# A change to a kernel

A Trainium2 kernel in raw Bass. Each change is traced through the code before it is run; then its result is given, and at the end why.

## The inputs

From the reference program:

~~~python
kernel_name = 'mk_adaln_attn_ffn_d2_seqx_r8_88fc5b'
~~~

The reference program's inputs, by name, type and shape:

~~~text
x: float32 [32, 32, 128]
itok_B_0_8: int32 [32]
itok_B_2_61: int32 [32]
itok_B_0_2: int32 [32]
L0_cond_W1: float32 [10, 128, 32]
L0_cond_b1: float32 [10, 32]
L0_cond_W2: float32 [10, 32, 128]
L0_cond_b2: float32 [10, 128]
L0_cond_gamma: float32 [10, 128]
L0_cond_beta: float32 [10, 128]
L0_attn_Wq: float32 [128, 128]
L0_attn_bq: float32 [128]
L0_attn_Wk: float32 [128, 128]
L0_attn_bk: float32 [128]
L0_attn_Wv: float32 [128, 128]
L0_attn_bv: float32 [128]
L0_attn_Wo: float32 [128, 128]
L0_attn_bo: float32 [128]
L0_cond2_weight: float32 [64, 128, 128]
L0_cond2_bias: float32 [64, 128]
L0_ffn_W1: float32 [128, 512]
L0_ffn_b1: float32 [512]
L0_ffn_A1: float32 [3, 128, 8]
L0_ffn_B1: float32 [3, 8, 512]
L0_ffn_R1: float32 [128, 3]
L0_ffn_W2: float32 [512, 128]
L0_ffn_b2: float32 [128]
L0_ffn_A2: float32 [3, 512, 8]
L0_ffn_B2: float32 [3, 8, 128]
L0_ffn_R2: float32 [512, 3]
L1_cond_expert_wi: float32 [4, 128, 512]
L1_cond_expert_wo: float32 [4, 512, 128]
L1_cond_share_wi: float32 [3, 128, 512]
L1_cond_share_wo: float32 [3, 512, 128]
L1_cond_gate_vecs: float32 [3, 4]
L1_cond_gate_w1: float32 [512, 128]
L1_cond_gate_w2: float32 [128, 4]
L1_attn_Wq: float32 [8, 128, 128]
L1_attn_bq: float32 [8, 128]
L1_attn_Wk: float32 [8, 128, 128]
L1_attn_bk: float32 [8, 128]
L1_attn_Wv: float32 [8, 128, 128]
L1_attn_bv: float32 [8, 128]
L1_attn_Wo: float32 [8, 128, 128]
L1_attn_bo: float32 [8, 128]
L1_attn_ln1_s: float32 [8, 128]
L1_attn_ln1_b: float32 [8, 128]
L1_attn_W1: float32 [8, 128, 512]
L1_attn_b1: float32 [8, 512]
L1_attn_W2: float32 [8, 512, 128]
L1_attn_b2: float32 [8, 128]
L1_attn_ln2_s: float32 [8, 128]
L1_attn_ln2_b: float32 [8, 128]
L1_cond2_wi: float32 [5, 128, 512]
L1_cond2_wo: float32 [5, 512, 128]
L1_cond2_swi: float32 [2, 128, 512]
L1_cond2_swo: float32 [2, 512, 128]
L1_cond2_g1: float32 [384, 128]
L1_cond2_g2: float32 [128, 3]
L1_ffn_q_node_w: float32 [15, 128]
L1_ffn_q_node_b: float32 [15]
L1_ffn_q_w1: float32 [16, 128, 64]
L1_ffn_q_b1: float32 [16, 64]
L1_ffn_q_w2: float32 [16, 64, 128]
L1_ffn_q_b2: float32 [16, 128]
L1_ffn_k_node_w: float32 [15, 128]
L1_ffn_k_node_b: float32 [15]
L1_ffn_k_w1: float32 [16, 128, 64]
L1_ffn_k_b1: float32 [16, 64]
L1_ffn_k_w2: float32 [16, 64, 128]
L1_ffn_k_b2: float32 [16, 128]
L1_ffn_v_node_w: float32 [15, 128]
L1_ffn_v_node_b: float32 [15]
L1_ffn_v_w1: float32 [16, 128, 64]
L1_ffn_v_b1: float32 [16, 64]
L1_ffn_v_w2: float32 [16, 64, 128]
L1_ffn_v_b2: float32 [16, 128]
~~~

## The kernel

This version passes the check below. Parts that the changes do not touch are left out, as marked.

~~~python
from contextlib import ExitStack
import numpy as np
import concourse.bass as bass
from concourse import mybir
F32 = mybir.dt.float32
BF16 = mybir.dt.bfloat16
I32 = mybir.dt.int32
ALU = mybir.AluOpType
ACT = mybir.ActivationFunctionType
AX_X = mybir.AxisListType.X
P = 128
B, S, D = 32, 32, 128
HALVES = (0, 1)
HB = B // 2
HT = HB * S
TILES = HT // P
BANKS = 4
LANGS, ADIM = 10, 32
LCH = -(-LANGS * ADIM // P)
HEADS, HD = 16, 8
QUAD = 32
HPQ = QUAD // HD
HG = HEADS // HPQ
GB = 4
NG = HB // GB
CATS = 64
FF = 512
FC = FF // P
ME, MR = 3, 8
MER = ME * MR
L1E, L1S = 4, 3
TYPES = 3
L2S = 2
LAYERS = 8
TREES, LEAVES, LEAFW = 3, 16, 64
NODES = LEAVES - 1
LFC = LEAVES * LEAFW // P
EPS_COND = 1e-5
EPS_ATTN = 1e-6
EPS_LN = 1e-6
LV = 7 + FC
V_BQ, V_BK, V_BV, V_S1, V_B1, V_S2, V_B2, V_FF = range(8)
R_LEAF = LV * LAYERS
R_ADAPT = 0
R_L0Q, R_L0K, R_L0V = LCH, LCH + 1, LCH + 2
R_END0 = R_L0V + 1
WARM = (16, 22, 8, 0, 0, 12)
FFN_BANK = (0, 2, 1, 0)
K_IOTA, K_LANG, K_HEAD, K_LEAF, K_SLOT, K_BAND = 0, 1, 4, 8, 16, 18
K_IDENT, K_ROPEQ, K_ROPEK, K_VMASK = 32, 32 + P, 32 + 2 * P, 32 + 3 * P
K_END = 32 + 4 * P
def shape_constants():
    k = np.zeros((P, K_END), np.float32)
    p = np.arange(P)
    k[:, K_IOTA] = p
    for c in range(LCH):
        k[:, K_LANG + c] = c * (P // ADIM) + p // ADIM
    for j in range(HPQ):
        k[:, K_HEAD + j] = (p % QUAD) // HD == j
# ... lines 60 to 78 left out
class Chain:
    def __init__(self, eng, sem):
        self.eng, self.sem, self.n, self.base = eng, sem, 0, None
    def step(self, ins):
        ins.then_inc(self.sem, 1)
        self.n += 1
    def sync(self):
        self.eng.wait_ge(self.sem, self.n if self.base is None else self.base + self.n)
    def link(self, ins):
        self.step(ins)
        self.sync()
    def mark(self, ins):
        self.step(ins)
        return self.n
    def after(self, place):
        self.eng.wait_ge(self.sem, place if self.base is None else self.base + place)
def expert_items(shares, experts):
    items = [(j, None, c, c == 0, c == FC - 1) for j in range(shares) for c in range(FC)]
    items += [(shares, e, c, e == 0 and c == 0, e == experts - 1 and c == FC - 1)
              for e in range(experts) for c in range(FC)]
    return items
def counts_of(items):
    seen = [0, 0]
    out = []
    for it in items:
        kind = int(it[1] is not None)
        out.append((kind, seen[kind]))
        seen[kind] += 1
    return out
def network(nc, I, konst, out):
    ctx = ExitStack()
    with ctx:
        def sb(name, shape, dt=F32):
            return ctx.enter_context(nc.sbuf_tensor(name, shape, dt))
# ... lines 113 to 169 left out
        cf = sb("cf", [P, 2, HT])
# ... lines 171 to 178 left out
        small2 = sb("small2", [P, 2, 64])
# ... lines 180 to 182 left out
        gsm = sb("gsm", [HB, 2, 16])
        gwb = sb("gwb", [HB, 2, 4, P])
        gcol = sb("gcol", [P, 2, 4, HB])
        grel = sb("grel", [P, 2, HB])
        dec = sb("dec", [P, 2, TILES * TREES, LEAVES])
        reach = sb("reach", [P, 2, TILES * TREES, 16])
# ... lines 189 to 191 left out
        Z = [sb(f"z{h}", [P, 16, HT]) for h in HALVES]
# ... lines 193 to 197 left out
        ps = [ctx.enter_context(nc.psum_tensor(f"ps{h}", [P, BANKS, HT], F32)) for h in HALVES]
        class Sems(dict):
            def __missing__(self, name):
                self[name] = ctx.enter_context(nc.semaphore(name))
                return self[name]
        S_ = Sems()
        names = """ld_rb p_rb p_fill ld_const ld_ids ld_x ld_rows0 ld_rows ld_a1 ld_rowsb ld_a ld_b ld_cat ld_c ld_d ld_e ld_f0 ld_f1 ld_g ld_h st_out
            dve pool act_own k_mem p_cols0 p_cols0c p_cols p_colsc p_watt p_wattc p_rope p_ropec p_keyb p_node p_nodec p_hot p_bat p_batc
            p_gw p_coef p_coefc
            x_tr x_f a_hid a_relu a_mask a_out a_tr a_cond var rstd xn
            b_qk b_k b_rep b_qe b_vr b_vx b_sc b_sub b_exp b_pt b_ctx b_ctxc b_out b_res b_tr b_xf
            c_mm c_out d_r1 d_z d_e d_zt d_ztc d_hid d_relu d_r2 d_out d_res d_tr d_xf
            e_hid e_ra e_rd e_acc e_accc e_g1 e_g1c e_g2 e_ge e_gw e_gb e_gbc e_out e_tr0
            f_q f_k f_v f_vb f_exp f_ln f_den f_ratio f_u f_o f_og f_tr f_x f_ft f_w1 f_h f_w2 f_w2g
            g_res g_tr g_xf
            g_hid g_ra g_rd g_acc g_accc g_g1 g_g1c g_g2 g_ge g_gw g_gb g_gbc g_out
            h_sc h_sel h_st h_stc h_stb h_lb h_lbc h_hid h_relu h_mask h_acc h_accc h_s h_sub h_exp h_pt h_o h_fin"""
        for n in names.split():
            S_[n]
        block = ctx.enter_context(nc.Block())
        def w_tree(t):
            w = tree_v[:, :] if t == 2 else big[:, t * 2 * LFC * P:(t + 1) * 2 * LFC * P]
            return w.rearrange("p (a c n) -> p a c n", a=2, c=LFC)
        def tok(h, i):
            return slice(i * P, (i + 1) * P)
        def z(h, n, k=1):
            return Z[h][:, n, :] if k == 1 else Z[h][:, n:n + k, :]
        def by_batch(ap):
            return ap.rearrange("p (b s) -> p b s", s=S)
        def row_part(n):
            return row_parts[:, n * 2 * LAYERS * D:(n + 1) * 2 * LAYERS * D]
        def spread(ap, n):
            return ap.unsqueeze(len(ap.shape)).to_broadcast([*ap.shape, n])
        def keys_by_quadrant(h):
            return z(h, 4, 4).rearrange("p g (b q s) -> p (g b) q s", b=GB, q=HG)
        def norm_count(l, h, n):
            first = isinstance(l, int) and l == 0
            last = isinstance(l, int) and l == LAYERS - 1
            if h == 0:
                return (1 if first else l * 4) if n == 0 else l * 4 + 3
            return l * 4 + 2 if n == 0 else l * 4 + (4 if last else 5)
        def back_count(l, h, n):
            if n == 1:
                return norm_count(l, h, 0) + 2
            if isinstance(l, int):
                return h + 1 if l == 0 else norm_count(l - 1, h, 1) + 2
            return l * 4 + (1 + 2 * h)
        E_ITEMS, G_ITEMS = expert_items(L1S, L1E), expert_items(L2S, TYPES)
        @block.sync
        def _(sp):
            def load(dst, src, sem):
                sp.dma_start(dst, src).then_inc(S_[sem], 16)
            def row(name):
                return I[name].rearrange("(a n) -> a n", a=1)
# ... lines 252 to 254 left out
            for n, name in enumerate(("itok_B_0_8", "itok_B_2_61", "itok_B_0_2")):
                load(ids[:, n, :], row(name).to_broadcast([P, B]), "ld_ids")
            sp.wait_ge(S_["k_mem"], 2)
            full = LANGS * ADIM // P
            b1a = I["L0_cond_b1"].rearrange("l a -> (l a)")
# ... lines 260 to 282 left out
            for t, q in enumerate("qkv"):
                load(rows[R_LEAF + t * LFC:R_LEAF + (t + 1) * LFC, :],
                     I[f"L1_ffn_{q}_b1"].rearrange("(c a) n -> c (a n)", a=P // LEAFW), "ld_rows")
            sp.wait_ge(S_["p_rb"], 5)
            for part in range(3):
                load(bias3[part:part + 1, :, :].rearrange("p l d -> p (l d)"), row_part(part), "ld_rb")
            sp.wait_ge(S_["ld_ids"], 48)
            with sp.Fori(0, B) as b:
                cat = sp.value_load(ids[0:1, 1, bass.ds(b, 1)], min_val=0, max_val=CATS - 1)
# ... lines 292 to 305 left out
            def load_ffns(wi, wo, n, at, sem):
                load(arena[:, at:at + n, 0, :], I[wi][0:n].rearrange("e d f -> d e f"), sem)
                for e in range(n):
                    load(arena[:, at + e, 1, :].rearrange("p (c n) -> p c n", c=FC),
                         I[wo][e].rearrange("(c p) n -> p c n", p=P), sem)
# ... lines 311 to 315 left out
            def load_layer(l, s):
                one = bass.ds(l, 1)
                for n, q in enumerate("qkvo"):
                    load(wl[s][:, n * D:(n + 1) * D].rearrange("p (a n) -> p a n", a=1),
                         I["L1_attn_W" + q][one].rearrange("a p n -> p a n"), f"ld_f{s}")
                load(wl[s][:, 4 * D:4 * D + FF].rearrange("p (a n) -> p a n", a=1),
                     I["L1_attn_W1"][one].rearrange("a p n -> p a n"), f"ld_f{s}")
                load(wl[s][:, 4 * D + FF:].rearrange("p (c n) -> p c n", c=FC),
                     I["L1_attn_W2"][one].rearrange("a (c p) n -> p (a c) n", p=P), f"ld_f{s}")
                load(vl[s][:, :].rearrange("p (a n) -> p a n", a=1),
                     cols[:, 0:LV * LAYERS].rearrange("p (l n) -> p l n", l=LAYERS)[:, one, :], f"ld_f{s}")
                for n in range(2):
                    load(rl[s][:, n:n + 1, :], bias3[:, bass.ds(l + n * LAYERS, 1), :], f"ld_f{s}")
            sp.wait_ge(S_["ld_rb"], 16 * 5)
            sp.wait_ge(S_["p_colsc"], 1)
            for s in range(2):
                load_layer(s, s)
            load(gate1b[:, :, :], I["L1_cond2_g1"].rearrange("(c p) n -> p c n", p=P), "ld_g")
            load(gate2b[:, :], I["L1_cond2_g2"], "ld_g")
            sp.wait_ge(S_["dve"], 2)
            for t, q in enumerate("qkv"):
                load(node_rows[t * LEAVES:t * LEAVES + NODES, :], I[f"L1_ffn_{q}_node_w"], "ld_h")
                load(node_bias[0:1, t * LEAVES:t * LEAVES + NODES], row(f"L1_ffn_{q}_node_b"), "ld_h")
                load(leaf_b2[t * QUAD:t * QUAD + LEAVES, :], I[f"L1_ffn_{q}_b2"], "ld_h")
            sp.wait_ge(S_["c_mm"], 2)
            for t, q in enumerate("qkv"):
                load(w_tree(t)[:, 0].rearrange("p c (a n) -> p (c a) n", a=P // LEAFW),
                     I[f"L1_ffn_{q}_w1"].rearrange("l d n -> d l n"), "ld_h")
                load(w_tree(t)[:, 1], I[f"L1_ffn_{q}_w2"].rearrange("(c a) n d -> (a n) c d", a=P // LEAFW), "ld_h")
            sp.wait_ge(S_["e_acc"], 2 * (L1S + 1))
            load_ffns("L1_cond2_swi", "L1_cond2_swo", L2S, 0, "ld_g")
            load_ffns("L1_cond2_wi", "L1_cond2_wo", TYPES, L2S, "ld_g")
            with sp.Fori(0, LAYERS // 2 - 1) as it:
                for s in range(2):
                    sp.wait_ge(S_["f_x"], it * 8 + (4 * s + 5))
                    load_layer(it * 2 + (2 + s), s)
            for h in HALVES:
                sp.wait_ge(S_["h_fin"], h + 1)
                sp.dma_start(out.rearrange("b s d -> (b s) d").rearrange("(n p) d -> p n d", p=P)
                             [:, h * TILES:(h + 1) * TILES, :], yt[:, h]).then_inc(S_["st_out"], 16)
            sp.wait_ge(S_["st_out"], 32)
        @block.gpsimd
        def _(pool):
            nc.gpsimd.memset(filler[:, :], 0.0).then_inc(S_["p_fill"], 1)
            nc.gpsimd.memset(rows0[:, :], 0.0).then_inc(S_["k_mem"], 1)
            nc.gpsimd.memset(rows[:, :], 0.0).then_inc(S_["k_mem"], 1)
            nc.gpsimd.memset(ones[:, :], 1.0).then_inc(S_["k_mem"], 1)
# ... lines 363 to 367 left out
            def root(n, half):
                pool.wait_ge(S_["var"], n)
                nc.gpsimd.tensor_tensor(rstd[:, half, :], rv[:, half, :], minus_half[:, :], ALU.pow
                                        ).then_inc(S_["rstd"], 1)
# ... lines 372 to 382 left out
            def layer(l):
                for h, m, n in ((1, l, 0), (0, l, 1), (0, l + 1, 0), (1, l, 1)):
                    root(norm_count(m, h, n) + 2, h)
# ... lines 386 to 394 left out
        def _(act):
            def copy(dst, src, sem):
                nc.scalar.activation(dst, src, ACT.Copy).then_inc(S_[sem], 1)
            def linear(dst, src, bias, scale=1.0):
                return nc.scalar.activation(dst, src, ACT.Identity, bias=bias, scale=scale)
            for h in HALVES:
# ... lines 401 to 429 left out
            for h in HALVES:
                act.wait_ge(S_["b_ctx"], h + 1)
                linear(z(h, 0), ps[h][:, 1, :], cols0[:, R_L0V:R_L0V + 1]).then_inc(S_["b_ctxc"], 1)
            for h in HALVES:
                act.wait_ge(S_["b_tr"], h + 1)
                copy(xf[:, h], ps[h][:, 3, :], "b_xf")
            def mixture(r):
                for h in HALVES:
                    act.wait_ge(S_["d_z"], 2 * (2 * r + h) + 1)
                    nc.scalar.activation(logit[:, h], logit[:, h], ACT.Exp).then_inc(S_["d_e"], 1)
                for h in HALVES:
                    act.wait_ge(S_["d_zt"], 2 * r + h + 1)
                    copy(zgt[:, h], ps[h][0:QUAD, 3, :], "d_ztc")
# ... lines 443 to 451 left out
            def experts(k, items, shares):
# ... lines 453 to 463 left out
                for h in HALVES:
                    act.wait_ge(S_[k + "_g1"], h + 1)
                    nc.scalar.activation(grel[:, h], ps[h][:, 0, 0:HB], ACT.Relu).then_inc(S_[k + "_g1c"], 1)
                for h in HALVES:
                    act.wait_ge(S_[k + "_g2"], 2 * h + 2)
                    nc.scalar.activation(gsm[:, h, 4:5 + shares], ps[h][0:HB, 1, 0:shares + 1], ACT.Exp,
                                         bias=gsm[:, h, 8:9], accum_out=gsm[:, h, 9:10]).then_inc(S_[k + "_ge"], 1)
                for h in HALVES:
                    act.wait_ge(S_[k + "_gb"], h + 1)
                    copy(gcol[:, h, 0:shares + 1, :].rearrange("p a b -> p (a b)"),
                         ps[h][:, 2, 0:(shares + 1) * HB], k + "_gbc")
            act.wait_ge(S_["p_gw"], 1)
            nc.scalar.activation(gvec[:, 1, :], gvec[:, 1, :], ACT.Exp, scale=10.0,
# ... lines 477 to 479 left out
            experts("e", E_ITEMS, L1S)
            def col(r, s):
                return vl[s][:, r:r + 1]
            def feature_maps(l, h, s):
                nc.scalar.preload_act_table_set("natural_log_exp_and_others")
                for bank, bias, dst, sem in ((2, V_BK, 6, "f_k"), (0, V_BQ, 4, "f_q")):
                    act.wait_ge(S_[sem], l * 2 + (h + 1))
                    nc.scalar.activation(z(h, dst), ps[h][:, bank, :], ACT.Exp, bias=col(bias, s)).then_inc(S_["f_exp"], 1)
            def value_bias(l, h, s):
                act.wait_ge(S_["f_v"], l * 2 + (h + 1))
                linear(z(h, 7), ps[h][:, 1, :], col(V_BV, s)).then_inc(S_["f_vb"], 1)
            def ratio(l, h):
                act.wait_ge(S_["f_den"], l * 2 + (h + 1))
                nc.scalar.activation(z(h, 10), z(h, 10), ACT.Ln, scale=1.0 / EPS_ATTN, bias=1.0
                                     ).then_inc(S_["f_ln"], 1)
                act.wait_ge(S_["f_ln"], l * 2 + (h + 1))
                nc.scalar.activation(z(h, 10), z(h, 10), ACT.Exp, scale=-1.0).then_inc(S_["f_ratio"], 1)
            def gelu_o(l, h):
                act.wait_ge(S_["f_o"], l * 2 + (h + 1))
                nc.scalar.activation(z(h, 4), ps[h][:, 0, :], ACT.Gelu_apprx_tanh).then_inc(S_["f_og"], 1)
            def affine(l, h, s, n):
                act.wait_ge(S_["f_tr"], norm_count(l, h, n))
                linear(cf[:, h], ps[h][:, 1, :], col((V_B1, V_B2)[n], s), col((V_S1, V_S2)[n], s)
                       ).then_inc(S_["f_x"], 1)
            def gelu_h(l, h, s, chunks):
                for c in chunks:
                    act.wait_ge(S_["f_w1"], l * (2 * FC) + (h * FC + c + 1))
                    nc.scalar.activation(z(h, c), ps[h][:, FFN_BANK[c], :], ACT.Gelu_apprx_tanh,
                                         bias=col(V_FF + c, s)).then_inc(S_["f_h"], 1)
            def gelu_f(l, h):
                act.wait_ge(S_["f_w2"], l * 2 + (h + 1))
                nc.scalar.activation(z(h, 5), ps[h][:, 2, :], ACT.Gelu_apprx_tanh).then_inc(S_["f_w2g"], 1)
            def segment(l, a, sa, m, b, sb_):
                if m is not None:
                    affine(m, b, sb_, 0)
                    gelu_h(m, b, sb_, (0, 1))
                if l is not None:
                    if not (isinstance(l, int) and l == 0):
                        affine(l - 1, a, 1 - sa, 1)
                    feature_maps(l, a, sa)
                    value_bias(l, a, sa)
                    ratio(l, a)
                if m is not None:
                    gelu_h(m, b, sb_, (2, 3))
                if l is not None:
                    gelu_o(l, a)
                if m is not None:
                    gelu_f(m, b)
            def layer(l, s):
                segment(l, 1, s, l, 0, s)
                segment(l + 1, 0, 1 - s, l, 1, s)
            segment(0, 0, 0, None, None, None)
            layer(0, 0)
            with act.Fori(0, LAYERS // 2 - 1) as it:
                layer(it * 2 + 1, 1)
                layer(it * 2 + 2, 0)
            last = LAYERS - 1
            segment(last, 1, 1, last, 0, 1)
            affine(last, 1, 1, 0)
            gelu_h(last, 1, 1, (0, 1))
            affine(last, 0, 1, 1)
            gelu_h(last, 1, 1, (2, 3))
            gelu_f(last, 1)
            affine(last, 1, 1, 1)
            for h in HALVES:
                act.wait_ge(S_["g_tr"], h + 1)
                copy(xf[:, h], ps[h][:, 2, :], "g_xf")
            experts("g", G_ITEMS, L2S)
            act.wait_ge(S_["p_node"], 1)
            copy(node_t[:, :], ps[1][:, 1, 0:TREES * LEAVES], "p_nodec")
            for h in HALVES:
                act.wait_ge(S_["h_st"], h + 1)
                copy(selt[:, h], ps[h][0:TREES * QUAD, 3, :], "h_stc")
            for t in range(TREES):
                for h in HALVES:
                    act.wait_ge(S_["h_lb"], 2 * t + h + 1)
                    copy(z(h, 12 + t), ps[h][:, t, :], "h_lbc")
            for n in range(TREES * LFC):
                t, c = divmod(n, LFC)
                for h in HALVES:
# ... lines 560 to 562 left out
                    nc.scalar.activation(z(h, 4 + n % 3), ps[h][:, n % 2, :], ACT.Relu,
                                         bias=cols[:, R_LEAF + n:R_LEAF + n + 1]).then_inc(S_["h_relu"], 1)
                if n % LFC == 1 and t > 0 or n == TREES * LFC - 1:
                    g = t if n == TREES * LFC - 1 else t - 1
                    for h in HALVES:
# ... lines 568 to 574 left out
        def _(dve):
            own = Chain(dve, S_["dve"])
            V = nc.vector
# ... lines 578 to 594 left out
            def add_residual(h, src, res):
                own.step(V.tensor_tensor(yt[:, h].rearrange("p i d -> p (i d)"), src, res, ALU.add))
            def stats(h, eps):
                own.sync()
                for i in range(TILES):
                    own.step(V.bn_stats(stat[:, h, i, :], yt[:, h, i, :]))
                own.sync()
                own.step(V.memset(after_stats[:, :], 0.0))
                for i in range(TILES):
                    own.step(V.bn_aggr(mv[:, h, i, :], stat[:, h, i, :]))
                own.sync()
                V.tensor_scalar(rv[:, h, :], mv[:, h, :, 1], eps, None, ALU.add).then_inc(S_["var"], 1)
                own.step(V.tensor_tensor(yt[:, h], yt[:, h], spread(mv[:, h, :, 0], D), ALU.subtract))
            def normalise(n, h):
                own.sync()
                dve.wait_ge(S_["rstd"], n)
                V.tensor_tensor(xn[:, h], yt[:, h], spread(rstd[:, h, :], D), ALU.mult).then_inc(S_["xn"], 1)
            for c in range(LCH):
                m = min(P, LANGS * ADIM - c * P)
# ... lines 614 to 619 left out
            for part in range(3):
                V.tensor_copy(row_part(part), row_bias).then_inc(S_["p_rb"], 1)
                if part < 2:
                    dve.wait_ge(S_["p_rb"], 2 * part + 1)
                    V.tensor_tensor(row_bias, row_bias, row_part(part), ALU.subtract).then_inc(S_["p_rb"], 1)
                    dve.wait_ge(S_["p_rb"], 2 * part + 2)
            for h in HALVES:
# ... lines 627 to 639 left out
            dve.wait_ge(S_["p_ropec"], 1)
            V.tensor_scalar(key_bias[:, :], vmask[:, 0:QUAD:HD], rope_bias[:, 1:2], None, ALU.mult).then_inc(S_["p_keyb"], 1)
            for h in HALVES:
                dve.wait_ge(S_["b_qk"], h + 1)
# ... lines 644 to 650 left out
            def grouped(ap, n=S):
                return ap.rearrange("p (a s) -> p a s", s=n)
            def values_and_scores(n):
                h, g = n % 2, n // 2
                dve.wait_ge(S_["b_vr"], n + 1)
                V.tensor_tensor(grouped(z(h, 12 + g), P), grouped(ps[h][:, 2, :], P),
                                vmask.unsqueeze(1).to_broadcast([P, GB, P]), ALU.mult).then_inc(S_["b_vx"], 1)
                dve.wait_ge(S_["b_sc"], n + 1)
                sc = ps[h][:, (3, 0)[g % 2], :]
                own.link(V.tensor_reduce(small[:, h, 0:16], grouped(sc), AX_X, ALU.max))
                V.tensor_tensor(grouped(z(h, 4 + g)), grouped(sc), spread(small[:, h, 0:16], S), ALU.subtract
                                ).then_inc(S_["b_sub"], 1)
            def probabilities(n):
                h, g = n % 2, n // 2
                dve.wait_ge(S_["b_exp"], n + 1)
                own.link(V.tensor_reduce(small[:, h, 16:32], grouped(z(h, 4 + g)), AX_X, ALU.add))
                own.link(V.reciprocal(small[:, h, 32:48], small[:, h, 16:32]))
                own.link(V.tensor_tensor(grouped(z(h, 4 + g)), grouped(z(h, 4 + g)), spread(small[:, h, 32:48], S), ALU.mult))
                V.transpose(z(h, 8 + g), z(h, 4 + g)).then_inc(S_["b_pt"], 1)
# ... lines 670 to 674 left out
            def residual(h, src, old, new, sem):
                V.tensor_tensor(new[:, h].rearrange("p i d -> p (i d)"), src, old[:, h].rearrange("p i d -> p (i d)"),
                                ALU.add).then_inc(S_[sem], 1)
            for h in HALVES:
                dve.wait_ge(S_["b_out"], h + 1)
                residual(h, ps[h][:, 2, :], xt[0], xt[1], "b_res")
            for h in HALVES:
                dve.wait_ge(S_["c_mm"], h + 1)
                V.tensor_tensor(by_batch(cf[:, h]), by_batch(ps[h][:, 0, :]), spread(cbias_b[:, h * HB:(h + 1) * HB], S),
                                ALU.add).then_inc(S_["c_out"], 1)
            def mixture(r):
                zr = [ps[h][:, (1, 0)[r], :].rearrange("p (i k) -> p i k", i=TILES) for h in HALVES]
                for h in HALVES:
# ... lines 688 to 698 left out
                    V.tensor_tensor(zg[:, h, :, 0:MER].rearrange("p i (e r) -> p i e r", e=ME),
                                    zr[h][:, :, 0:MER].rearrange("p i (e r) -> p i e r", e=ME),
                                    spread(logit[:, h], MR), ALU.mult).then_inc(S_["d_z"], 1)
            dve.wait_ge(S_["k_mem"], 7)
            mixture(0)
# ... lines 704 to 708 left out
            own.link(V.tensor_reduce(gred[:, 0:1], gvec[:, 0, :], AX_X, ALU.max))
            V.tensor_scalar(gvec[:, 1, :], gvec[:, 0, :], gred[:, 0:1], None, ALU.subtract).then_inc(S_["p_gw"], 1)
            dve.wait_ge(S_["p_gw"], 2)
            own.link(V.reciprocal(gred[:, 2:3], gred[:, 1:2]))
# ... lines 713 to 715 left out
            def experts(k, items, shares, coef):
# ... lines 717 to 726 left out
                for h in HALVES:
                    dve.wait_ge(S_[k + "_g2"], 2 * h + 1)
                    V.tensor_reduce(gsm[:, h, 8:9], ps[h][0:HB, 1, 0:m], AX_X, ALU.max, negate=True
                                    ).then_inc(S_[k + "_g2"], 1)
                for h in HALVES:
                    dve.wait_ge(S_[k + "_ge"], h + 1)
                    own.link(V.reciprocal(gsm[:, h, 10:11], gsm[:, h, 9:10]))
                    own.link(V.tensor_scalar(gsm[:, h, 0:m], gsm[:, h, 4:4 + m], gsm[:, h, 10:11], None, ALU.mult))
                    V.tensor_copy(gwb[:, h, 0:m, :], spread(gsm[:, h, 0:m], P)).then_inc(S_[k + "_gw"], 1)
                for h in HALVES:
                    dve.wait_ge(S_[k + "_gbc"], h + 1)
                    for j in range(m):
                        g = shares if j == 0 else j - 1
                        own.step(V.tensor_tensor(by_batch(z(h, g)), by_batch(z(h, g)), spread(gcol[:, h, j, :], S), ALU.mult))
                    own.sync()
                    for j in range(1, m - 1):
                        own.link(V.tensor_tensor(z(h, 0), z(h, 0), z(h, j), ALU.add))
                    V.tensor_tensor(cf[:, h], z(h, 0), z(h, m - 1), ALU.add).then_inc(S_[k + "_out"], 1)
            dve.wait_ge(S_["p_coefc"], 1)
            experts("e", E_ITEMS, L1S, type_coef)
            def col(r, s):
                return vl[s][:, r:r + 1]
            def keys(l, h, s):
                ksum, kv = small[:, h, 0:HB], small[:, h, HB:2 * HB]
                dve.wait_ge(S_["f_exp"], l * 4 + (2 * h + 1))
                k_less = own.mark(V.tensor_scalar(z(h, 6), z(h, 6), 1.0, 1.0, ALU.min, ALU.subtract))
                dve.wait_ge(S_["f_exp"], l * 4 + (2 * h + 2))
                q_less = own.mark(V.tensor_scalar(z(h, 4), z(h, 4), 1.0, 1.0, ALU.min, ALU.subtract))
                own.after(k_less)
                k_done = own.mark(V.scalar_tensor_tensor(z(h, 8), ps[h][:, 2, :], col(V_BK, s), z(h, 6), ALU.add, ALU.max))
                own.after(q_less)
                q_done = own.mark(V.scalar_tensor_tensor(z(h, 11), ps[h][:, 0, :], col(V_BQ, s), z(h, 4), ALU.add, ALU.max))
                own.after(k_done)
                sums = own.mark(V.tensor_reduce(small2[:, h, 0:HB], by_batch(z(h, 8)), AX_X, ALU.add))
                dve.wait_ge(S_["f_vb"], l * 2 + (h + 1))
                products = own.mark(V.scalar_tensor_tensor(z(h, 9), z(h, 8), 1.0, z(h, 7), ALU.add, ALU.mult))
                own.after(sums)
                own.link(V.tensor_scalar(ksum, small2[:, h, 0:HB], float(S), None, ALU.add))
                V.scalar_tensor_tensor(by_batch(z(h, 10)), by_batch(z(h, 11)), 1.0, spread(ksum, S), ALU.add, ALU.mult
                                       ).then_inc(S_["f_den"], 1)
                own.step(V.tensor_reduce(kv, by_batch(z(h, 9)), AX_X, ALU.add))
                own.link(V.reciprocal(small2[:, h, HB:2 * HB], ksum))
                own.link(V.scalar_tensor_tensor(small2[:, h, 2 * HB:3 * HB], small2[:, h, HB:2 * HB], -1.0, kv,
                                                ALU.mult, ALU.mult))
            def values(l, h):
                dve.wait_ge(S_["f_ratio"], l * 2 + (h + 1))
                V.scalar_tensor_tensor(by_batch(z(h, 12)), by_batch(z(h, 10)), 1.0, spread(small2[:, h, 2 * HB:3 * HB], S),
                                       ALU.subtract, ALU.mult).then_inc(S_["f_u"], 1)
            def norm_sum(l, h, n):
                dve.wait_ge(S_["f_ft"], back_count(l, h, n))
                dve.wait_ge(S_[("f_og", "f_w2g")[n]], l * 2 + (h + 1))
                add_residual(h, ps[h][:, 3, :], z(h, 4 + n))
            def norm_scale(l, h, n):
                normalise(norm_count(l, h, n) + 2, h)
            def segment(l, a, sa, m, b):
                keys(l, a, sa)
                values(l, a)
                norm_sum(l, a, 0)
                stats(a, EPS_LN)
                if m is not None:
                    norm_sum(m, b, 1)
                norm_scale(l, a, 0)
                if m is not None:
                    stats(b, EPS_LN)
                    norm_scale(m, b, 1)
            def layer(l, s):
                segment(l, 1, s, l, 0)
                segment(l + 1, 0, 1 - s, l, 1)
            segment(0, 0, 0, None, None)
            lead = own.n
            layer(0, 0)
            per = own.n - lead
            with dve.Fori(0, LAYERS // 2 - 1) as it:
                own.base, own.n = it * (2 * per) + (lead + per), 0
                layer(it * 2 + 1, 1)
                layer(it * 2 + 2, 0)
                assert own.n == 2 * per, (own.n, per)
            own.base, own.n = None, lead + (LAYERS - 1) * per
            last = LAYERS - 1
            segment(last, 1, 1, last, 0)
            norm_sum(last, 1, 1)
            stats(1, EPS_LN)
            norm_scale(last, 1, 1)
            for h in HALVES:
                dve.wait_ge(S_["f_ft"], norm_count(last, h, 1) + 2)
                residual(h, ps[h][:, 3, :], xt[0], xt[1], "g_res")
            experts("g", G_ITEMS, L2S, type_mask)
            own.step(V.memset(sel[:, :, :, :, :], 0.0))
            for h in HALVES:
                dve.wait_ge(S_["h_sc"], h + 1)
                sc = ps[h][:, 0, 0:TILES * 64].rearrange("p (i k) -> p i k", i=TILES)[:, :, 0:TREES * LEAVES]
                d = dec[:, h]
                own.link(V.tensor_scalar(d.rearrange("p (i t) k -> p i (t k)", i=TILES), sc, 0.0, None, ALU.is_ge))
                r = reach[:, h]
                own.step(V.tensor_copy(r[:, :, 1], d[:, :, 0]))
                own.link(V.tensor_scalar(r[:, :, 0], d[:, :, 0], -1.0, 1.0, ALU.mult, ALU.add))
                at, new, first = 0, 2, 1
                while first < NODES:
# ... lines 825 to 830 left out
                    pair = dst.rearrange("p n (k two) -> p n k two", two=2)
                    own.link(V.tensor_tensor(pair[:, :, :, 1], src, d[:, :, first:first + k], ALU.mult))
                    ins = V.tensor_tensor(pair[:, :, :, 0], src, pair[:, :, :, 1], ALU.subtract)
                    if 2 * k == LEAVES:
                        ins.then_inc(S_["h_sel"], 1)
# ... lines 836 to 841 left out
            for n in range(TREES * LFC):
                t, c = divmod(n, LFC)
                for h in HALVES:
                    dve.wait_ge(S_["h_lbc"], 2 * t + h + 1)
                    dve.wait_ge(S_["h_relu"], 2 * n + h + 1)
                    V.scalar_tensor_tensor(z(h, 8 + n % 3), z(h, 12 + t), kc[:, K_LEAF + c:K_LEAF + c + 1], z(h, 4 + n % 3),
                                           ALU.is_equal, ALU.mult).then_inc(S_["h_mask"], 1)
            for h in HALVES:
                own.step(V.memset(z(h, 12), 0.0))
# ... lines 851 to 873 left out
        def _(pe):
            T = nc.tensor
            def turn(dst, srcs, sem, n=P, m=P):
                for i, s in enumerate(srcs):
                    ins = T.transpose(dst[:, i * P:(i + 1) * P], s, ident)
                ins.then_inc(S_[sem], 1)
            def keep_warm(n, bank):
                for _ in range(n):
                    T.matmul(bank, filler[:, :].to_broadcast([P, P]), filler[:, :].to_broadcast([P, HT]), start=True, stop=True)
# ... lines 883 to 933 left out
            for h in HALVES:
                pe.wait_ge(S_["a_cond"], h + 1)
                T.matmul(ps[h][:, 1, :], w_att[:, 1, :], cf[:, h], start=True, stop=True)
                T.matmul(ps[h][:, 0, :], w_att[:, 0, :], cf[:, h], start=True, stop=True).then_inc(S_["b_qk"], 1)
            def batch(ap, b):
                return ap[:, b * S:(b + 1) * S]
# ... lines 940 to 957 left out
            def context(n):
                h, g = n % 2, n // 2
                pe.wait_ge(S_["b_pt"], n + 1)
                for b in range(GB):
                    for q in range(HG):
                        r = slice(q * QUAD, (q + 1) * QUAD)
                        at = (b * HG + q) * S
                        col = (g * GB + b) * S
                        ins = T.matmul(ps[h][r, 1, col:col + S], z(h, 12 + g)[:, b * D + q * QUAD:b * D + (q + 1) * QUAD],
                                       z(h, 8 + g)[:, at:at + S], start=True, stop=True, tile_position=(0, q * QUAD))
                if g == NG - 1:
                    ins.then_inc(S_["b_ctx"], 1)
# ... lines 970 to 1000 left out
            def turn_parts(r):
                for h in HALVES:
                    pe.wait_ge(S_["d_z"], 2 * (2 * r + h) + 2)
                    turn(ps[h][0:QUAD, 3, :], [zg[:, h, i, :] for i in range(TILES)], "d_zt")
# ... lines 1005 to 1015 left out
            for h in HALVES:
                pe.wait_ge(S_["d_relu"], 2 * (FC - 1) + h + 1)
                for i in range(TILES):
                    for c in range(FC):
# ... lines 1020 to 1034 left out
            def experts(k, items, shares, xin, g1, g2):
                kinds = counts_of(items)
                def hidden(n):
                    j, e, c, first, last = items[n]
                    slot = j if e is None else shares + e
                    for h in HALVES:
                        if n == 0:
                            pe.wait_ge(S_[xin], h + 1)
                        if n >= 2:
                            kind, at = kinds[n - 2]
                            pe.wait_ge(S_[k + ("_ra", "_rd")[kind]], 2 * at + h + 1)
                        T.matmul(ps[h][:, n % 2, :], arena[:, slot, 0, c * P:(c + 1) * P], xf[:, h], start=True, stop=True
                                 ).then_inc(S_[k + "_hid"], 1)
                def output(n):
                    j, e, c, first, last = items[n]
                    slot = j if e is None else shares + e
                    kind, at = kinds[n]
                    for h in HALVES:
                        pe.wait_ge(S_[k + ("_ra", "_rd")[kind]], 2 * at + h + 1)
                        if first and j >= 2:
                            pe.wait_ge(S_[k + "_accc"], 2 * (j - 2) + h + 1)
                        ins = T.matmul(ps[h][:, 2 + j % 2, :], arena[:, slot, 1, c * P:(c + 1) * P], z(h, 4 + n % 4),
                                       start=first, stop=last)
                        if last:
                            ins.then_inc(S_[k + "_acc"], 1)
# ... lines 1060 to 1077 left out
                for h in HALVES:
                    pe.wait_ge(S_[k + "_gw"], h + 1)
                    for j in range(shares + 1):
                        ins = T.matmul(ps[h][:, 2, j * HB:(j + 1) * HB], gwb[:, h, j, :], ident[0:HB, 0:HB],
                                       start=True, stop=True)
                    ins.then_inc(S_[k + "_gb"], 1)
# ... lines 1084 to 1091 left out
            for h in HALVES:
                pe.wait_ge(S_["e_out"], h + 1)
                turn(ps[h][:, 3, :], [cf[:, h][:, tok(h, i)] for i in range(TILES)], "f_ft")
            def project(l, h, s, n):
                T.matmul(ps[h][:, (0, 2, 1)[n], :], wl[s][:, n * D:(n + 1) * D], cf[:, h], start=True, stop=True
                         ).then_inc(S_[("f_q", "f_k", "f_v")[n]], 1)
            def bias_rows(h, bank, n, s):
                T.matmul(ps[h][:, bank, :], ones3[:, :], rl[s][:, n:n + 1, :].to_broadcast([3, TILES, D]),
                         start=True, stop=False)
            def attn_out(l, h, s):
                pe.wait_ge(S_["f_den"], l * 2 + (h + 1))
                bias_rows(h, 0, 0, s)
                pe.wait_ge(S_["f_u"], l * 2 + (h + 1))
                for i in range(TILES):
                    ins = T.matmul(ps[h][:, 0, tok(h, i)], z(h, 12)[:, tok(h, i)], wl[s][:, 3 * D:4 * D], start=False,
                                   stop=(i == TILES - 1))
                ins.then_inc(S_["f_o"], 1)
            def turns(l, h, n):
                pe.wait_ge(S_["xn"], norm_count(l, h, n) + 2)
                turn(ps[h][:, 1, :], [xn[:, h, i, :] for i in range(TILES)], "f_tr")
            def turns_back(l, h, n):
                pe.wait_ge(S_["f_x"], norm_count(l, h, n))
                turn(ps[h][:, 3, :], [cf[:, h][:, tok(h, i)] for i in range(TILES)], "f_ft")
            def ffn_in(l, h, s, chunks):
                for c in chunks:
                    if c == 3:
                        pe.wait_ge(S_["f_h"], l * (2 * FC) + (h * FC + 1))
                    T.matmul(ps[h][:, FFN_BANK[c], :], wl[s][:, 4 * D + c * P:4 * D + (c + 1) * P], cf[:, h],
                             start=True, stop=True).then_inc(S_["f_w1"], 1)
            def ffn_out(l, h, s, chunks):
                if 0 in chunks:
                    pe.wait_ge(S_["f_h"], l * (2 * FC) + (h * FC + 2))
                    bias_rows(h, 2, 1, s)
                for c in chunks:
                    if c >= 2:
                        pe.wait_ge(S_["f_h"], l * (2 * FC) + (h * FC + c + 1))
                    for i in range(TILES):
                        ins = T.matmul(ps[h][:, 2, tok(h, i)], z(h, c)[:, tok(h, i)],
                                       wl[s][:, 4 * D + FF + c * D:4 * D + FF + (c + 1) * D], start=False,
                                       stop=(c == FC - 1 and i == TILES - 1))
                if FC - 1 in chunks:
                    ins.then_inc(S_["f_w2"], 1)
            def arrived(s, k):
                pe.wait_ge(S_[f"ld_f{s}"], k)
            def segment(l, a, sa, m, b, sb_):
                if m is not None:
                    turns(m, b, 0)
                    pe.wait_ge(S_["f_x"], norm_count(m, b, 0))
                    ffn_in(m, b, sb_, (0, 1))
                if l is not None:
                    if not (isinstance(l, int) and l == 0):
                        turns(l - 1, a, 1)
                        pe.wait_ge(S_["f_x"], norm_count(l - 1, a, 1))
                    project(l, a, sa, 1)
                    project(l, a, sa, 0)
                    project(l, a, sa, 2)
                if m is not None:
                    ffn_in(m, b, sb_, (2, 3))
                    turns_back(m, b, 0)
                if l is not None:
                    if not (isinstance(l, int) and l == 0):
                        turns_back(l - 1, a, 1)
                if m is not None:
                    ffn_out(m, b, sb_, (0, 1))
                if l is not None:
                    attn_out(l, a, sa)
                if m is not None:
                    ffn_out(m, b, sb_, (2, 3))
                    keep_warm(WARM[5], ps[b][:, 0, :])
            def layer(l, s, next_loaded):
                segment(l, 1, s, l, 0, s)
                arrived(1 - s, next_loaded)
                segment(l + 1, 0, 1 - s, l, 1, s)
            loaded = 16 * 9
            arrived(0, loaded)
            segment(0, 0, 0, None, None, None)
            layer(0, 0, loaded)
            with pe.Fori(0, LAYERS // 2 - 1) as it:
                layer(it * 2 + 1, 1, it * loaded + 2 * loaded)
                layer(it * 2 + 2, 0, it * loaded + 2 * loaded)
            last = LAYERS - 1
            segment(last, 1, 1, last, 0, 1)
            turns(last, 1, 0)
            pe.wait_ge(S_["f_x"], norm_count(last, 1, 0))
            ffn_in(last, 1, 1, (0, 1))
            turns(last, 0, 1)
            ffn_in(last, 1, 1, (2, 3))
            turns_back(last, 1, 0)
            turns_back(last, 0, 1)
            ffn_out(last, 1, 1, (0, 1, 2, 3))
            turns(last, 1, 1)
            turns_back(last, 1, 1)
            for h in HALVES:
                pe.wait_ge(S_["g_res"], h + 1)
                turn(ps[h][:, 2, :], [xt[1][:, h, i, :] for i in range(TILES)], "g_tr")
            pe.wait_ge(S_["ld_g"], 16 * (4 + L2S + TYPES))
# ... lines 1188 to 1193 left out
            for h in HALVES:
                pe.wait_ge(S_["g_out"], h + 1)
                for i in range(TILES):
                    dst = ps[h][:, 0, i * 64:i * 64 + TREES * LEAVES]
                    T.matmul(dst, cf[:, h][:, tok(h, i)], node_t[:, :], start=True, stop=False)
                    ins = T.matmul(dst, ones[:, :], node_bias[:, :], start=False, stop=True)
                ins.then_inc(S_["h_sc"], 1)
# ... lines 1201 to 1209 left out
            def leaf_hidden(n):
                t, c = divmod(n, LFC)
                for h in HALVES:
                    if n < 2:
                        pe.wait_ge(S_["h_lbc"], 2 * TREES - 1 + h)
                    else:
                        pe.wait_ge(S_["h_relu"], 2 * (n - 2) + h + 1)
                    T.matmul(ps[h][:, n % 2, :], w_tree(t)[:, 0, c, :], cf[:, h], start=True, stop=True
                             ).then_inc(S_["h_hid"], 1)
# ... lines 1219 to 1263 left out
def kernel(**inputs):
# ... lines 1265 to 1268 left out
    for name, value in inputs.items():
        a = np.ascontiguousarray(value)
        arrays[f"in_{name}"] = a
        aps[name] = nc.dram_tensor(f"in_{name}", a.shape, mybir.dt.from_np(a.dtype), kind="ExternalInput").ap()
    k = shape_constants()
    arrays["shape_constants"] = k
    konst = nc.dram_tensor("shape_constants", k.shape, F32, kind="ExternalInput").ap()
    out = nc.dram_tensor("out", (B, S, D), F32, kind="ExternalOutput").ap()
# ... lines 1277 to 1280 left out
~~~

## The check

Each version is built for the chip and then run in the instruction-level simulator with its race detector on. The run must end, and the outputs must be finite and agree with the reference within bounds. A version can fail by a data race, a semaphore race, a deadlock, NaN or inf, wrong values, a read of memory that it has not written, or a refusal by the build. The simulator fills memory that was never written with NaN and refuses most reads of bytes that still belong to an earlier tile.

## Change 1, to the kernel above

~~~diff
--- before.py
+++ after.py
@@ -44,7 +44,7 @@
 R_ADAPT = 0
 R_L0Q, R_L0K, R_L0V = LCH, LCH + 1, LCH + 2
 R_END0 = R_L0V + 1
-WARM = (16, 22, 8, 0, 0, 12)
+WARM = (16, 22, 8, 0, 0, 12, 2)
 FFN_BANK = (0, 2, 1, 0)
 K_IOTA, K_LANG, K_HEAD, K_LEAF, K_SLOT, K_BAND = 0, 1, 4, 8, 16, 18
 K_IDENT, K_ROPEQ, K_ROPEK, K_VMASK = 32, 32 + P, 32 + 2 * P, 32 + 3 * P
@@ -208,7 +208,7 @@
             b_qk b_k b_rep b_qe b_vr b_vx b_sc b_sub b_exp b_pt b_ctx b_ctxc b_out b_res b_tr b_xf
             c_mm c_out d_r1 d_z d_e d_zt d_ztc d_hid d_relu d_r2 d_out d_res d_tr d_xf
             e_hid e_ra e_rd e_acc e_accc e_g1 e_g1c e_g2 e_ge e_gw e_gb e_gbc e_out e_tr0
-            f_q f_k f_v f_vb f_exp f_ln f_den f_ratio f_u f_o f_og f_tr f_x f_ft f_w1 f_h f_w2 f_w2g
+            f_q f_k f_v f_vb f_exp f_ln f_den f_ratio f_u f_o f_og f_tr f_x f_y f_ft f_w1 f_h f_w2 f_w2g
             g_res g_tr g_xf
             g_hid g_ra g_rd g_acc g_accc g_g1 g_g1c g_g2 g_ge g_gw g_gb g_gbc g_out
             h_sc h_sel h_st h_stc h_stb h_lb h_lbc h_hid h_relu h_mask h_acc h_accc h_s h_sub h_exp h_pt h_o h_fin"""
@@ -347,7 +347,7 @@
             load_ffns("L1_cond2_wi", "L1_cond2_wo", TYPES, L2S, "ld_g")
             with sp.Fori(0, LAYERS // 2 - 1) as it:
                 for s in range(2):
-                    sp.wait_ge(S_["f_x"], it * 8 + (4 * s + 5))
+                    sp.wait_ge(S_["f_y"], it * 4 + (2 * s + 2))
                     load_layer(it * 2 + (2 + s), s)
             for h in HALVES:
                 sp.wait_ge(S_["h_fin"], h + 1)
@@ -497,10 +497,9 @@
             def gelu_o(l, h):
                 act.wait_ge(S_["f_o"], l * 2 + (h + 1))
                 nc.scalar.activation(z(h, 4), ps[h][:, 0, :], ACT.Gelu_apprx_tanh).then_inc(S_["f_og"], 1)
-            def affine(l, h, s, n):
-                act.wait_ge(S_["f_tr"], norm_count(l, h, n))
-                linear(cf[:, h], ps[h][:, 1, :], col((V_B1, V_B2)[n], s), col((V_S1, V_S2)[n], s)
-                       ).then_inc(S_["f_x"], 1)
+            def affine(l, h, s):
+                act.wait_ge(S_["f_tr"], norm_count(l, h, 0))
+                linear(cf[:, h], ps[h][:, 1, :], col(V_B1, s), col(V_S1, s)).then_inc(S_["f_x"], 1)
             def gelu_h(l, h, s, chunks):
                 for c in chunks:
                     act.wait_ge(S_["f_w1"], l * (2 * FC) + (h * FC + c + 1))
@@ -511,19 +510,18 @@
                 nc.scalar.activation(z(h, 5), ps[h][:, 2, :], ACT.Gelu_apprx_tanh).then_inc(S_["f_w2g"], 1)
             def segment(l, a, sa, m, b, sb_):
                 if m is not None:
-                    affine(m, b, sb_, 0)
+                    affine(m, b, sb_)
                     gelu_h(m, b, sb_, (0, 1))
                 if l is not None:
-                    if not (isinstance(l, int) and l == 0):
-                        affine(l - 1, a, 1 - sa, 1)
                     feature_maps(l, a, sa)
                     value_bias(l, a, sa)
                     ratio(l, a)
                 if m is not None:
-                    gelu_h(m, b, sb_, (2, 3))
+                    gelu_h(m, b, sb_, (2,))
                 if l is not None:
                     gelu_o(l, a)
                 if m is not None:
+                    gelu_h(m, b, sb_, (3,))
                     gelu_f(m, b)
             def layer(l, s):
                 segment(l, 1, s, l, 0, s)
@@ -535,12 +533,9 @@
                 layer(it * 2 + 2, 0)
             last = LAYERS - 1
             segment(last, 1, 1, last, 0, 1)
-            affine(last, 1, 1, 0)
-            gelu_h(last, 1, 1, (0, 1))
-            affine(last, 0, 1, 1)
-            gelu_h(last, 1, 1, (2, 3))
+            affine(last, 1, 1)
+            gelu_h(last, 1, 1, range(FC))
             gelu_f(last, 1)
-            affine(last, 1, 1, 1)
             for h in HALVES:
                 act.wait_ge(S_["g_tr"], h + 1)
                 copy(xf[:, h], ps[h][:, 2, :], "g_xf")
@@ -749,36 +744,40 @@
             def keys(l, h, s):
                 ksum, kv = small[:, h, 0:HB], small[:, h, HB:2 * HB]
                 dve.wait_ge(S_["f_exp"], l * 4 + (2 * h + 1))
-                k_less = own.mark(V.tensor_scalar(z(h, 6), z(h, 6), 1.0, 1.0, ALU.min, ALU.subtract))
+                own.link(V.tensor_scalar(z(h, 6), z(h, 6), 1.0, 1.0, ALU.min, ALU.subtract))
+                k_done = own.mark(V.scalar_tensor_tensor(z(h, 8), ps[h][:, 2, :], col(V_BK, s), z(h, 6), ALU.add, ALU.max))
                 dve.wait_ge(S_["f_exp"], l * 4 + (2 * h + 2))
                 q_less = own.mark(V.tensor_scalar(z(h, 4), z(h, 4), 1.0, 1.0, ALU.min, ALU.subtract))
-                own.after(k_less)
-                k_done = own.mark(V.scalar_tensor_tensor(z(h, 8), ps[h][:, 2, :], col(V_BK, s), z(h, 6), ALU.add, ALU.max))
-                own.after(q_less)
-                q_done = own.mark(V.scalar_tensor_tensor(z(h, 11), ps[h][:, 0, :], col(V_BQ, s), z(h, 4), ALU.add, ALU.max))
                 own.after(k_done)
                 sums = own.mark(V.tensor_reduce(small2[:, h, 0:HB], by_batch(z(h, 8)), AX_X, ALU.add))
-                dve.wait_ge(S_["f_vb"], l * 2 + (h + 1))
-                products = own.mark(V.scalar_tensor_tensor(z(h, 9), z(h, 8), 1.0, z(h, 7), ALU.add, ALU.mult))
+                own.after(q_less)
+                own.step(V.scalar_tensor_tensor(z(h, 11), ps[h][:, 0, :], col(V_BQ, s), z(h, 4), ALU.add, ALU.max))
                 own.after(sums)
                 own.link(V.tensor_scalar(ksum, small2[:, h, 0:HB], float(S), None, ALU.add))
                 V.scalar_tensor_tensor(by_batch(z(h, 10)), by_batch(z(h, 11)), 1.0, spread(ksum, S), ALU.add, ALU.mult
                                        ).then_inc(S_["f_den"], 1)
-                own.step(V.tensor_reduce(kv, by_batch(z(h, 9)), AX_X, ALU.add))
-                own.link(V.reciprocal(small2[:, h, HB:2 * HB], ksum))
+                dve.wait_ge(S_["f_vb"], l * 2 + (h + 1))
+                products = own.mark(V.scalar_tensor_tensor(z(h, 9), z(h, 8), 1.0, z(h, 7), ALU.add, ALU.mult))
+                own.step(V.reciprocal(small2[:, h, HB:2 * HB], ksum))
+                own.after(products)
+                own.link(V.tensor_reduce(kv, by_batch(z(h, 9)), AX_X, ALU.add))
                 own.link(V.scalar_tensor_tensor(small2[:, h, 2 * HB:3 * HB], small2[:, h, HB:2 * HB], -1.0, kv,
                                                 ALU.mult, ALU.mult))
             def values(l, h):
                 dve.wait_ge(S_["f_ratio"], l * 2 + (h + 1))
                 V.scalar_tensor_tensor(by_batch(z(h, 12)), by_batch(z(h, 10)), 1.0, spread(small2[:, h, 2 * HB:3 * HB], S),
                                        ALU.subtract, ALU.mult).then_inc(S_["f_u"], 1)
+            def affine(l, h, s):
+                dve.wait_ge(S_["f_tr"], norm_count(l, h, 1))
+                V.tensor_scalar(cf[:, h], ps[h][:, 1, :], col(V_S2, s), col(V_B2, s), ALU.mult, ALU.add
+                                ).then_inc(S_["f_y"], 1)
             def norm_sum(l, h, n):
                 dve.wait_ge(S_["f_ft"], back_count(l, h, n))
                 dve.wait_ge(S_[("f_og", "f_w2g")[n]], l * 2 + (h + 1))
                 add_residual(h, ps[h][:, 3, :], z(h, 4 + n))
             def norm_scale(l, h, n):
                 normalise(norm_count(l, h, n) + 2, h)
-            def segment(l, a, sa, m, b):
+            def segment(l, a, sa, m, b, sb_):
                 keys(l, a, sa)
                 values(l, a)
                 norm_sum(l, a, 0)
@@ -789,10 +788,11 @@
                 if m is not None:
                     stats(b, EPS_LN)
                     norm_scale(m, b, 1)
+                    affine(m, b, sb_)
             def layer(l, s):
-                segment(l, 1, s, l, 0)
-                segment(l + 1, 0, 1 - s, l, 1)
-            segment(0, 0, 0, None, None)
+                segment(l, 1, s, l, 0, s)
+                segment(l + 1, 0, 1 - s, l, 1, s)
+            segment(0, 0, 0, None, None, None)
             lead = own.n
             layer(0, 0)
             per = own.n - lead
@@ -803,10 +803,11 @@
                 assert own.n == 2 * per, (own.n, per)
             own.base, own.n = None, lead + (LAYERS - 1) * per
             last = LAYERS - 1
-            segment(last, 1, 1, last, 0)
+            segment(last, 1, 1, last, 0, 1)
             norm_sum(last, 1, 1)
             stats(1, EPS_LN)
             norm_scale(last, 1, 1)
+            affine(last, 1, 1)
             for h in HALVES:
                 dve.wait_ge(S_["f_ft"], norm_count(last, h, 1) + 2)
                 residual(h, ps[h][:, 3, :], xt[0], xt[1], "g_res")
@@ -1109,8 +1110,10 @@
             def turns(l, h, n):
                 pe.wait_ge(S_["xn"], norm_count(l, h, n) + 2)
                 turn(ps[h][:, 1, :], [xn[:, h, i, :] for i in range(TILES)], "f_tr")
+            def scaled(l, h, n):
+                pe.wait_ge(S_[("f_x", "f_y")[n]], l * 2 + (h + 1))
             def turns_back(l, h, n):
-                pe.wait_ge(S_["f_x"], norm_count(l, h, n))
+                scaled(l, h, n)
                 turn(ps[h][:, 3, :], [cf[:, h][:, tok(h, i)] for i in range(TILES)], "f_ft")
             def ffn_in(l, h, s, chunks):
                 for c in chunks:
@@ -1136,12 +1139,14 @@
             def segment(l, a, sa, m, b, sb_):
                 if m is not None:
                     turns(m, b, 0)
-                    pe.wait_ge(S_["f_x"], norm_count(m, b, 0))
+                    keep_warm(WARM[6], ps[b][:, 0, :])
+                    scaled(m, b, 0)
                     ffn_in(m, b, sb_, (0, 1))
                 if l is not None:
                     if not (isinstance(l, int) and l == 0):
                         turns(l - 1, a, 1)
-                        pe.wait_ge(S_["f_x"], norm_count(l - 1, a, 1))
+                        keep_warm(WARM[6], ps[a][:, 0, :])
+                        scaled(l - 1, a, 1)
                     project(l, a, sa, 1)
                     project(l, a, sa, 0)
                     project(l, a, sa, 2)
@@ -1172,7 +1177,7 @@
             last = LAYERS - 1
             segment(last, 1, 1, last, 0, 1)
             turns(last, 1, 0)
-            pe.wait_ge(S_["f_x"], norm_count(last, 1, 0))
+            scaled(last, 1, 0)
             ffn_in(last, 1, 1, (0, 1))
             turns(last, 0, 1)
             ffn_in(last, 1, 1, (2, 3))
~~~

### Trace

1. The hunks in order.
 - `WARM` gains index 6, value 2.
 - A new semaphore `f_y` is named.
 - The sync engine gates `load_layer` on `f_y` instead of `f_x`.
 - On ScalarE, `affine` keeps only n=0. The n=1 calls leave `segment` and the tail, and `gelu_h` chunk 3 moves behind `gelu_o`.
 - On VectorE, `keys` is reordered (z 4, 6, 7, 8, 9, 10, 11, `small`, `small2`, PSUM banks 0 and 2).
 - On VectorE, a new `affine` reads bank 1, writes `cf` and increments `f_y`. It is called from `segment` and the tail.
 - On TensorE, `scaled` replaces the `f_x` waits, and `keep_warm(WARM[6], …)` writes bank 0 at two places in `segment`.

2. Name and count. `S_` makes one more semaphore. The printed list holds about 150, under the 256 the Trainium skill gives. Index 6 exists in the seven-element tuple. Closed.

3. Do the split counts match? `scaled` waits for `l * 2 + (h + 1)`.
 - ScalarE n=0 calls run (0,0), (0,1), (1,0)…, so `f_x` reaches 1, 2, 3.
 - VectorE n=1 calls: layer(0) gives (0,0) then (0,1), so `f_y` is 1, 2. Layer 3 gives 7, 8. In layer 7 the segment gives 15 and the tail gives 16.
 - `turns_back(last, 0, 1)` waits for 15 and `turns_back(last, 1, 1)` for 16. These agree.
 - `f_tr` still counts both kinds in TensorE order. In layer 7, `turns(7,1,0)` is 30, `turns(7,0,1)` is 31 and `turns(7,1,1)` is 32, equal to `norm_count`. ScalarE waits for 30; VectorE waits for 31 and 32.

4. Can a weight load overwrite slot data still in use? At it=0, s=0 the gate is `f_y` ≥ 2, which is affine (0,1), the same event the old `f_x` ≥ 5 named. At it=2, s=1 it is 12, affine (5,1), before layer 7 goes into slot 1.
 Other readers of slot 0 must also be finished by then. ScalarE's `gelu_h` reads `vl`; that affine follows `norm_sum(0,1,1)`, which waits for `f_w2g`, after all `gelu_h` of that half. TensorE's last reads of `wl` and `rl` precede `f_w2`, which ScalarE waited for. VectorE's `col` reads in `keys` were synced by later `own.link` calls, and the affine's own read increments `f_y`. Every reader is covered.

5. Could the new VectorE wait close a cycle? Affine (l,1) waits for `turns(l,1,1)`, in TensorE segment (l+1,1 | l+1,0). Before it stand `turns(l+1,0,0)`, whose `xn` comes from `norm_scale(l+1,0,0)` earlier in the same VectorE segment; then `scaled`, from ScalarE's first instruction of its next segment; then `ffn_in` (0,1), which has no wait.
 ScalarE reaches that segment after `gelu_f(l,1)`, already required by `norm_sum(l,1,1)`. The `arrived` before layer l's second segment needs `f_y` for (l-1,1), whose turn is in the first segment. In the tail, affine (7,0) needs `turns(last, 0, 1)`, behind only `scaled(last,1,0)` and `ffn_in`. No cycle results.

6. Chunk 3 after `gelu_o`: TensorE runs `ffn_out` (0,1), then `attn_out`, then `ffn_out` (2,3). `gelu_o` needs `f_o`, which needs `f_den` and `f_u`, neither of which needs chunk 3. Chunk 3's bank 0 is in half b while `attn_out` writes bank 0 of half a. Its reader still precedes the `f_h` wait for c=3. Nothing is stuck.

7. Does the first `keep_warm` destroy live bank 0 in half b? It follows `turns(m,b,0)`, which waited for `xn`. That came after `norm_sum(m,b,0)`, which waited for `f_og`, so `gelu_o` had read the bank. VectorE's q read was synced before `f_den`.
 The second writes bank 0 of half a after `turns(l-1,a,1)`. Its last content was FFN chunk 3 of l-1, and `ffn_out` waited for that chunk's `f_h`. The real matmuls that follow use `start=True` on the same queue, and the Trainium skill says matmuls complete in program order. Both writes land in dead space.

8. PSUM sharing in `keys`. The early `scalar_tensor_tensor` reads bank 2 after the first `f_exp`, when ScalarE has finished bank 2 and may be on bank 0: different banks. The bank 0 read comes after the second `f_exp`. Value projection and `value_bias` use bank 1. No collision.

9. Data order in `keys`. z 6 is linked before z 8 reads it. `sums` follows `after(k_done)`, and the z 11 write follows `after(q_less)`. The `ksum` link waits for every count, z 11 included, so the `f_den` producer reads finished operands.
 `products` reads z 8, complete, and z 7 after `f_vb`. The reciprocal reads linked `ksum`; the kv reduction follows `after(products)` and its link covers the reciprocal. The `small2` product follows and is linked before `values`. VectorE is strict FIFO, so each partial `after` names the intended completion. The chain count is 10 before and 10 after; `per` is itself counted in the trace of `layer(0, 0)`, and each `layer` call makes the same steps, so `per` and its assertion agree.

10. The new VectorE `affine`: one PSUM tensor input, two `[P, 1]` scalars from the one tensor `vl`, so one dtype, output in SBUF. This is legal. The argument order matches `1.0, 1.0, ALU.min, ALU.subtract`: multiply by S2, add B2, equal to the former scale and bias.
 For `cf`, earlier readers are `ffn_in` and `turns_back(m,b,0)`; VectorE waited for that `f_ft` through `back_count`. ScalarE's next write to `cf[:, h]` waits for `f_tr` of a turn that TensorE issued after `project` and `turns_back` of the old value, themselves behind `f_y`. Both directions are ordered.

11. Bank 1: `turns(l-1,a,1)` overwrites chunk 2, whose `f_h` was waited for. `project` V comes after `scaled`, so VectorE's read is done. In half b, chunk 2 comes after `f_x`. In the tail, `turns(last,1,1)` follows `ffn_out` of all chunks.

12. The omitted parts of `experts` and others do not print any use of `f_x`; nothing rests on them. No fault was found. The riskiest access is VectorE's write of `cf[:, h]` beside ScalarE's, closed by `dve.wait_ge(S_["f_tr"], norm_count(l, h, 1))` with the `f_ft` wait before it, and by `scaled`. The forecast is a pass.

Verdict before the run: it passes the check (chance of passing: 90 in 100).

### Result

The version passed the check.

## Why change 1 passed

A near version failed with a data race:

~~~text
PsumBankConflict: PSUM bank conflict (core 0): PE WRITE(ps0) and the earlier Activation READ(ps0) both use PSUM bank 1, partitions 0-31, and nothing orders them: the earlier instruction is Activation instruction #94 and engine PE is only synchronized with Activation instructions through #93.
Prior Instruction I-583 : ACT Activation wait:S[f_v]>=1 out=[dt.float32@z0_set+3584:[[8192, 128], [1, 512]]] in=[dt.float32@ps0_set+512:[[2048, 128], [1, 512]], dt.float32@vl0_set+2:[[11, 128], [1, 1]], 1, 0] func=ActivationFunctionType.Identity  update:S[f_vb]++1
[cut]
~~~

From that version to this one:

~~~diff
--- before.py
+++ after.py
@@ -45,5 +45,5 @@
 R_L0Q, R_L0K, R_L0V = LCH, LCH + 1, LCH + 2
 R_END0 = R_L0V + 1
-WARM = (16, 22, 8, 0, 0, 12, 4, 4)
+WARM = (16, 22, 8, 0, 0, 12, 2)
 FFN_BANK = (0, 2, 1, 0)
 K_IOTA, K_LANG, K_HEAD, K_LEAF, K_SLOT, K_BAND = 0, 1, 4, 8, 16, 18
@@ -1103,5 +1103,4 @@
                 pe.wait_ge(S_["f_den"], l * 2 + (h + 1))
                 bias_rows(h, 0, 0, s)
-                keep_warm(WARM[7], ps[h][:, 1, :])
                 pe.wait_ge(S_["f_u"], l * 2 + (h + 1))
                 for i in range(TILES):
~~~

The easiest thing to break was what `f_den` promises. The old `keys` waited on `f_vb` before issuing the `f_den` producer, so `f_den` implied that `value_bias` had read bank 1. Now `dve.wait_ge(S_["f_vb"], …)` stands after that producer, so `f_den` implies nothing about that read.

The version holds because TensorE writes nothing to that half's bank 1 between its value projection and `turns(l, h, 0)`. That turn waits on `xn`, which follows `norm_sum`'s wait on `f_og`; ScalarE issues `gelu_o` after `value_bias`, and VectorE has itself waited on `f_vb`. After `f_den`, `attn_out` writes only bank 0, through `bias_rows(h, 0, 0, s)`, and VectorE's read of it completes before `f_den`.

The near version had `keep_warm(WARM[7], ps[h][:, 1, :])` between the `f_den` and `f_u` waits. The message names the ScalarE read of `ps0` bank 1 that waits `S[f_v]>=1` and updates `f_vb`: `value_bias(0, 0, 0)`. The TensorE write is cut off, but it is that line: the only other difference is how many times `keep_warm(WARM[6], …)` writes bank 0.

The rule is in the message and in the Trainium skill: two engines on one PSUM bank and quadrant must be ordered.

The trace in hindsight. The forecast was right. Steps 7, 9 and 10 carry it, closing bank 0, the chain order and `cf`. Steps 8 and 11 never ask who may write bank 1 after `value_bias`, and no step says that `f_den` stopped implying `f_vb`.

Step 5, "behind only `scaled(last,1,0)` and `ffn_in`", is false: `turns(last, 1, 0)` also precedes, waiting for `xn` at 32; `norm_scale(last, 1, 0)` supplies it earlier in the same VectorE segment, so no cycle.

Step 7, "Its last content was FFN chunk 3 of l-1", is false: `keep_warm(WARM[5], ps[b][:, 0, :])` wrote bank 0 after that; it is dead data too.

The pass settles the deadlock and weight-reload doubts in the simulator; a chip run is not run.

To carry over. When a semaphore's producer is moved ahead of a wait, list what that semaphore used to imply, and check that every PSUM bank written after waiting on it has its readers ordered by what it still implies or by another wait.
